# A change to a kernel

A Trainium2 kernel in Tile for eight cores. Each change is traced through the code before it is run; then its result is given, and at the end why.

## The inputs

From the reference program:

~~~python
kernel_name = 'mk_xattn_ffn_d1_seqx_r8_baec4b'
~~~

The reference program's inputs, by name, type and shape, before any split over the cores:

~~~text
x: bfloat16 [4, 256, 128]
ctx_1024: bfloat16 [4, 1601, 128]
L0_xattn_Wq: bfloat16 [128, 128]
L0_xattn_bq: bfloat16 [128]
L0_xattn_Wk: bfloat16 [128, 128]
L0_xattn_bk: bfloat16 [128]
L0_xattn_Wv: bfloat16 [128, 128]
L0_xattn_bv: bfloat16 [128]
L0_xattn_Wo: bfloat16 [128, 128]
L0_xattn_bo: bfloat16 [128]
L0_ffn_Wr: bfloat16 [8, 128]
L0_ffn_W1: bfloat16 [8, 128, 512]
L0_ffn_b1: bfloat16 [8, 512]
L0_ffn_Wo: bfloat16 [512, 128]
L0_ffn_bo: bfloat16 [128]
L0_ffn_gamma: bfloat16 [128]
L0_ffn_beta: bfloat16 [128]
~~~

## The kernel

This version passes the check below.

~~~python
from contextlib import ExitStack
from concourse import mybir
from concourse.masks import make_identity
A = mybir.AluOpType
AF = mybir.ActivationFunctionType
X = mybir.AxisListType.X
BF = mybir.dt.bfloat16
F32 = mybir.dt.float32
U32 = mybir.dt.uint32
NK = 1601
NC = 13
NKP = NC * 128
H = 16
TGT = 801.0
NCOUNT = 6
NG = 4
GS = 4
STAGGER = 0.75
def _method(g, p, i):
    if i == 3 and 1 <= p <= 3:
        return "A"
    if i < 2 and 1 <= p <= 4:
        return "M"
    return "D"
def input_shard_spec():
    return {
        "x": (("core_a", "core_b"), "hbm", None),
        "ctx_1024": (("core_a", "core_b"), None, None),
    }
def kernel(tc, ins, outs):
    nc = tc.nc
    with (
        ExitStack() as ES,
        tc.sbuf_pool(name="cst", bufs=1) as C,
        tc.sbuf_pool(name="work", bufs=1) as W,
        tc.sbuf_pool(name="rot", bufs=3) as R,
    ):
        zer = C.tile([128, 512], BF, name="zer")
        nc.vector.memset(zer[:], 0.0)
        ctx = C.tile([128, NC, 128], BF, name="ctx")
        nc.vector.memset(ctx[:, 12, :], 0.0)
        cin = ins["ctx_1024"][0]
        nc.sync.dma_start(out=ctx[:, 0:12, :], in_=cin[0:1536, :].rearrange("(p c) d -> p c d", c=12))
        xt = C.tile([128, 128], BF, name="xt")
        nc.scalar.dma_start(out=xt[:], in_=ins["x"][0])
        nc.sync.dma_start(out=ctx[0:65, 12, :], in_=cin[1536:1601, :])
        wraw = C.tile([128, 4, 128], BF, name="wraw")
        wnames = ["L0_xattn_Wk", "L0_xattn_Wq", "L0_xattn_Wv", "L0_xattn_Wo"]
        nc.scalar.dma_start(out=wraw[:, 0, :], in_=ins[wnames[0]][:, :])
        nc.sync.dma_start(out=wraw[:, 1, :], in_=ins[wnames[1]][:, :])
        bq = C.tile([128, 1], BF, name="bq")
        nc.sync.dma_start(out=bq[:], in_=ins["L0_xattn_bq"][:].rearrange("(p o) -> p o", o=1))
        nc.sync.dma_start(out=wraw[:, 2, :], in_=ins[wnames[2]][:, :])
        nc.sync.dma_start(out=wraw[:, 3, :], in_=ins[wnames[3]][:, :])
        wr = C.tile([8, 128], BF, name="wr")
        nc.sync.dma_start(out=wr[:], in_=ins["L0_ffn_Wr"][:, :])
        bcs = C.tile([128, 3, 128], BF, name="bcs")
        for i, n in enumerate(["L0_xattn_bv", "L0_ffn_gamma", "L0_ffn_beta"]):
            nc.sync.dma_start(out=bcs[:, i, :], in_=ins[n][:].rearrange("(o d) -> o d", o=1).broadcast_to([128, 128]))
        brow = C.tile([1, 2, 128], BF, name="brow")
        nc.sync.dma_start(out=brow[:, 0, :], in_=ins["L0_xattn_bo"][:].rearrange("(o d) -> o d", o=1))
        nc.sync.dma_start(out=brow[:, 1, :], in_=ins["L0_ffn_bo"][:].rearrange("(o d) -> o d", o=1))
        bcol = C.tile([128, 1], BF, name="bcol")
        nc.sync.dma_start(out=bcol[:], in_=ins["L0_xattn_bo"][:].rearrange("(p o) -> p o", o=1))
        b1 = C.tile([8, 512], BF, name="b1")
        nc.sync.dma_start(out=b1[:], in_=ins["L0_ffn_b1"][:, :])
        w1 = C.tile([128, 8, 512], BF, name="w1")
        nc.sync.dma_start(out=w1[:], in_=ins["L0_ffn_W1"].rearrange("e d i -> d e i"))
        wo2 = C.tile([128, 4, 128], BF, name="wo2")
        nc.sync.dma_start(out=wo2[:], in_=ins["L0_ffn_Wo"].rearrange("(c p) d -> p c d", p=128))
        idb = C.tile([128, 128], BF, name="idb")
        make_identity(nc, idb[:])
        hmf = C.tile([128, 16], F32, name="hmf")
        nc.gpsimd.memset(hmf[:], 1.0)
        nc.gpsimd.affine_select(out=hmf[:], in_=hmf[:], compare_op=A.is_ge, fill=0.0, base=0,
                                pattern=[[-8, 16]], channel_multiplier=1)
        nc.gpsimd.affine_select(out=hmf[:], in_=hmf[:], compare_op=A.is_ge, fill=0.0, base=7,
                                pattern=[[8, 16]], channel_multiplier=-1)
        mhalf = C.tile([128, 1], F32, name="mhalf")
        nc.vector.memset(mhalf[:], -0.5)
        mone = C.tile([128, 1], F32, name="mone")
        nc.vector.memset(mone[:], -1.0)
        ones = C.tile([128, 128], BF, name="ones")
        nc.vector.memset(ones[:], 1.0)
        hmb = C.tile([128, 16], BF, name="hmb")
        nc.vector.tensor_copy(hmb[:], hmf[:])
        negi = C.tile([128, 128], BF, name="negi")
        def layernorm_stats(src, eps, nm):
            st = W.tile([128, 6], F32, name=nm + "s")
            ag = W.tile([128, 2], F32, name=nm + "a")
            rs = W.tile([128, 1], F32, name=nm + "r")
            nc.vector.bn_stats(out=st[:], in_=src)
            nc.vector.bn_aggr(out=ag[:], in_=st[:])
            nc.vector.tensor_scalar(rs[:], ag[:, 1:2], eps, None, op0=A.add)
            nc.gpsimd.tensor_tensor(rs[:], rs[:], mhalf[:], op=A.pow)
            return ag, rs
        cT = C.tile([128, NKP], BF, name="cT")
        kT = C.tile([128, NKP], BF, name="kT")
        nc.vector.memset(kT[:, NK:NKP], 0.0)
        wT = C.tile([128, 4, 128], BF, name="wT")
        wkT, wqT, wvT, woT = (wT[:, i, :] for i in range(4))
        qT = W.tile([128, 128], BF, name="qT")
        qz = W.tile([128, 16, 128], BF, name="qz")
        kmean = W.tile([128, 1], F32, name="kmean")
        def head_mask(g, eng):
            eng.tensor_tensor(
                qz[:, 4 * g:4 * g + 4, :],
                qT[:].rearrange("p (o q) -> p o q", o=1).broadcast_to([128, 4, 128]),
                hmb[:, 4 * g:4 * g + 4].rearrange("p (h o) -> p h o", o=1).broadcast_to([128, 4, 128]), op=A.mult)
        with tc.psum_pool(name="pro", bufs=1) as PP:
            warm = PP.tile([128, 512], F32, name="warm")
            for i in range(7):
                nc.tensor.matmul(warm[:], zer[:, 0:128], zer[:], start=True, stop=True)
            mps = PP.tile([128, 512], F32, name="mps")
            for c in range(NC):
                nc.tensor.matmul(mps[:, 0:1], ctx[:, c, :], ones[:, 0:1], start=c == 0, stop=c == NC - 1)
            cps = [PP.tile([128, 1024], BF, name=f"cps{j}") for j in range(2)]
            for c in range(NC):
                nc.tensor.transpose(cps[c // 8][:, (c % 8) * 128:(c % 8 + 1) * 128], ctx[:, c, :], idb[:])
            wps = warm[:].bitcast(BF)
            nc.tensor.transpose(wps[:, 0:128], wraw[:, 0, :], idb[:])
            nc.vector.tensor_copy(wkT, wps[:, 0:128])
            nc.scalar.copy(cT[:, 0:512], cps[0][:, 0:512])
            nc.vector.tensor_copy(cT[:, 512:1024], cps[0][:, 512:1024])
            nc.scalar.copy(cT[:, 1024:1664], cps[1][:, 0:640])
            sums = W.tile([128, 1], F32, name="sums")
            nc.vector.tensor_copy(sums[:], mps[:, 0:1])
            mhl = W.tile([128, 2], BF, name="mhl")
            nc.vector.tensor_scalar(mhl[:, 0:1], sums[:], 1.0 / NK, None, op0=A.mult)
            nc.vector.scalar_tensor_tensor(mhl[:, 1:2], sums[:], 1.0 / NK, mhl[:, 0:1], op0=A.mult, op1=A.subtract)
            nc.tensor.matmul(mps[:, 2:4], wkT, mhl[:], start=True, stop=True)
            nkm = W.tile([128, 1], F32, name="nkm")
            nc.vector.tensor_reduce(kmean[:], mps[:, 2:4], axis=X, op=A.add)
            nc.vector.tensor_scalar(nkm[:], kmean[:], -1.0, None, op0=A.mult)
            ag, rs = layernorm_stats(xt[:], 1e-5, "l1")
            xn = W.tile([128, 128], BF, name="xn")
            nc.vector.tensor_scalar(xn[:], xt[:], ag[:, 0:1], rs[:, 0:1], op0=A.subtract, op1=A.mult)
            qps = PP.tile([128, 512], F32, name="qps")
            qpb = qps[:].bitcast(BF)
            nc.tensor.transpose(qpb[:, 0:128], wraw[:, 1, :], idb[:])
            nc.vector.tensor_copy(wqT, qpb[:, 0:128])
            nc.tensor.transpose(qpb[:, 128:256], xn[:], idb[:])
            xnT = W.tile([128, 128], BF, name="xnT")
            nc.vector.tensor_copy(xnT[:], qpb[:, 128:256])
            nc.tensor.matmul(qps[:, 256:384], wqT, xnT[:], start=True, stop=True)
            bqf = W.tile([128, 1], F32, name="bqf")
            nc.vector.tensor_copy(bqf[:], bq[:])
            nc.vector.tensor_scalar(qT[:], qps[:, 256:384], bqf[:, 0:1], 8.0 ** -0.5, op0=A.add, op1=A.mult)
            head_mask(0, nc.vector)
            for j, (lo, hi) in enumerate([(0, 512), (512, 1024), (1024, 1536), (1536, NK)]):
                kps = PP.tile([128, 512], F32, tag="kps", name="kps", bufs=3)
                nc.tensor.matmul(kps[:, 0:hi - lo], wkT, cT[:, lo:hi], start=True, stop=True)
                if j % 2 == 0:
                    nc.scalar.activation(kT[:, lo:hi], kps[:, 0:hi - lo], AF.Identity, bias=nkm[:, 0:1])
                else:
                    nc.vector.tensor_scalar(kT[:, lo:hi], kps[:, 0:hi - lo], kmean[:, 0:1], None, op0=A.subtract)
            for i in (2, 3):
                nc.tensor.transpose(wps[:, i * 128:(i + 1) * 128], wraw[:, i, :], idb[:])
            nc.vector.tensor_copy(wT[:, 2:4, :], wps[:, 256:512].rearrange("p (a b) -> p a b", a=2))
        PB = tc.psum_pool(name="big", bufs=3, reuse_waits="tile")
        PM = tc.psum_pool(name="misc", bufs=1, reuse_waits="tile")
        PB, PM = ES.enter_context(PB), ES.enter_context(PM)
        nc.vector.tensor_scalar(negi[:], idb[:], -1.0e30, None, op0=A.mult)
        y = C.tile([128, H, NK + 1], BF, name="y")
        negmask = [C.tile([128, NKP], BF, name=f"nm{i}") for i in range(4)]
        for m in negmask:
            nc.gpsimd.memset(m[:, NK:NKP], 0.0)
        def scores(g):
            for i in range(GS):
                h = g * GS + i
                for j in range(2):
                    lo, hi = (0, 1024) if j == 0 else (1024, NK)
                    yps = PB.tile([128, 1024], F32, tag="big", name="yps")
                    for a in range(lo, hi, 512):
                        b = min(hi, a + 512)
                        nc.tensor.matmul(yps[:, a - lo:b - lo], qz[:, h, :], kT[:, a:b], start=True, stop=True)
                    if g == 0 and j == 1:
                        nc.vector.tensor_copy(y[:, h, lo:hi], yps[:, 0:hi - lo])
                    else:
                        nc.scalar.copy(y[:, h, lo:hi], yps[:, 0:hi - lo])
        scores(0)
        head_mask(1, nc.vector)
        head_mask(2, nc.gpsimd)
        head_mask(3, nc.gpsimd)
        gps = PM.tile([128, 512], F32, tag="m", name="gps")
        for c in range(NC):
            nc.tensor.matmul(gps[:, 0:128], ctx[:, c, :], ctx[:, c, :], start=c == 0, stop=c == NC - 1)
        gram = W.tile([128, 128], BF, name="gram")
        nc.vector.tensor_scalar(gram[:], gps[:, 0:128], 1.0 / NK, None, op0=A.mult)
        t1p = PM.tile([128, 512], F32, tag="m", name="t1p")
        nc.tensor.matmul(t1p[:, 0:128], gram[:], wkT, start=True, stop=True)
        t1 = W.tile([128, 128], BF, name="t1")
        nc.vector.tensor_copy(t1[:], t1p[:, 0:128])
        cvp = PM.tile([128, 512], F32, tag="m", name="cvp")
        nc.tensor.matmul(cvp[:, 0:128], wkT, t1[:], start=True, stop=True)
        cvb = W.tile([128, 128], BF, name="cvb")
        nc.vector.tensor_tensor(cvb[:].rearrange("p (h d) -> p h d", d=8),
                                cvp[:, 0:128].rearrange("p (h d) -> p h d", d=8),
                                hmf[:].rearrange("p (h o) -> p h o", o=1).broadcast_to([128, 16, 8]), op=A.mult)
        qcp = PM.tile([128, 512], F32, tag="m", name="qcp")
        nc.tensor.matmul(qcp[:, 0:128], cvb[:], qT[:], start=True, stop=True)
        prod = W.tile([128, 128], BF, name="prod")
        nc.vector.tensor_tensor(prod[:], qcp[:, 0:128], qT[:], op=A.mult)
        s2p = PM.tile([128, 512], F32, tag="m", name="s2p")
        nc.tensor.matmul(s2p[:, 0:16], prod[:], hmb[:], start=True, stop=True)
        kmz = W.tile([128, 16], BF, name="kmz")
        nc.vector.tensor_scalar(kmz[:], hmf[:], kmean[:, 0:1], None, op0=A.mult)
        nc.tensor.matmul(s2p[:, 16:32], qT[:], kmz[:], start=True, stop=True)
        half = C.tile([128, 1], F32, name="half")
        nc.vector.memset(half[:], 0.5)
        sg = W.tile([128, 16], F32, name="sg")
        mu = W.tile([128, 16], F32, name="mu")
        nc.vector.tensor_copy(mu[:], s2p[:, 16:32])
        nc.vector.tensor_tensor(sg[:], mu[:], mu[:], op=A.mult)
        nc.vector.tensor_tensor(sg[:], s2p[:, 0:16], sg[:], op=A.subtract)
        nc.vector.tensor_scalar(sg[:], sg[:], 1e-30, None, op0=A.max)
        nc.gpsimd.tensor_tensor(sg[:], sg[:], half[:].broadcast_to([128, 16]), op=A.pow)
        vx = C.tile([128, NC, 16, 9], BF, name="vx")
        def values():
            nc.gpsimd.memset(vx[:, :, :, 8:9], 1.0)
            nc.gpsimd.memset(vx[64:128, 12, :, 8:9], 0.0)
            nc.gpsimd.memset(vx[64:65, 12, :, 8:9], 1.0)
            for j in range(2):
                n = 8 if j == 0 else 5
                vps = PB.tile([128, 1024], F32, tag="big", name="vps")
                for c in range(n):
                    cc = j * 8 + c
                    nc.tensor.matmul(vps[:, c * 128:(c + 1) * 128], cT[:, cc * 128:(cc + 1) * 128], wvT, start=True, stop=True)
                nc.scalar.copy(vx[:, j * 8:j * 8 + n, :, 0:8],
                               vps[:, 0:n * 128].rearrange("p (c h d) -> p c h d", c=n, h=16))
        iota = C.tile([128, 8], F32, name="iota")
        wom = W.tile([128, 8], BF, name="wom")
        lx = W.tile([128, 8], F32, name="lx")
        def router_prep():
            for e in range(8):
                nc.gpsimd.memset(iota[:, e:e + 1], float(e))
            idf = C.tile([128, 128], F32, name="idf")
            nc.gpsimd.tensor_scalar(idf[:], idb[:], 1.0, None, op0=A.mult)
            wrm = W.tile([8, 1], F32, name="wrm")
            nc.vector.tensor_reduce(wrm[:], wr[:], axis=X, op=A.add)
            nc.vector.tensor_scalar(wrm[:], wrm[:], 1.0 / 128, None, op0=A.mult)
            wrc = W.tile([8, 128], F32, name="wrc")
            nc.vector.tensor_scalar(wrc[:], wr[:], wrm[:, 0:1], None, op0=A.subtract)
            wrp = PM.tile([128, 512], F32, tag="m", name="wrp")
            nc.tensor.transpose(wrp[:, 0:8], wrc[:], idf[0:8, 0:8])
            wrT = W.tile([128, 8], F32, name="wrT")
            nc.vector.tensor_copy(wrT[:], wrp[:, 0:8])
            wof = W.tile([128, 128], F32, name="wof")
            nc.gpsimd.tensor_scalar(wof[:], wraw[:, 3, :], 1.0, None, op0=A.mult)
            womp = PM.tile([128, 512], F32, tag="m", name="womp")
            nc.tensor.matmul(womp[:, 0:8], wof[:], wrT[:], start=True, stop=True)
            nc.vector.tensor_copy(wom[:], womp[:, 0:8])
            xf = W.tile([128, 128], F32, name="xf")
            nc.gpsimd.tensor_scalar(xf[:], xt[:], 1.0, None, op0=A.mult)
            xtp = PM.tile([128, 512], F32, tag="m", name="xtp")
            nc.tensor.transpose(xtp[:, 0:128], xf[:], idf[:])
            xbT = W.tile([128, 128], F32, name="xbT")
            bcf = W.tile([128, 1], F32, name="bcf")
            nc.vector.tensor_copy(bcf[:], bcol[:])
            nc.vector.tensor_scalar(xbT[:], xtp[:, 0:128], bcf[:, 0:1], None, op0=A.add)
            lxp = PM.tile([128, 512], F32, tag="m", name="lxp")
            nc.tensor.matmul(lxp[:, 0:8], xbT[:], wrT[:], start=True, stop=True)
            nc.vector.tensor_copy(lx[:], lxp[:, 0:8])
        ops_ = PM.tile([128, 512], F32, tag="o", name="ops_")
        nc.tensor.matmul(ops_[:, 0:144], zer[:, 0:128], zer[:, 0:144], start=True, stop=False)
        st = []
        for g in range(NG):
            h0 = g * GS
            sl = W.tile([128, 2, 2, GS], F32, name=f"sl{g}")
            te = W.tile([128, 2, GS], F32, name=f"te{g}")
            nc.gpsimd.memset(te[:, 0, :], 0.0)
            nc.gpsimd.memset(sl[:, 0, 1, :], TGT + 0.39894 * NK)
            nc.gpsimd.memset(sl[:, 1, 1, :], TGT - 0.39894 * NK)
            nc.gpsimd.tensor_scalar(sl[:, 0, 0, :], sg[:, h0:h0 + GS], 1.0, None, op0=A.mult)
            nc.gpsimd.tensor_scalar(sl[:, 1, 0, :], sg[:, h0:h0 + GS], -1.0, None, op0=A.mult)
            st.append(dict(sl=sl, te=te,
                           mk=W.tile([128, 3, GS], F32, name=f"mk{g}"),
                           xx=W.tile([128, 2, 2, GS], F32, name=f"xx{g}"),
                           yy=W.tile([128, 2, 2, GS], F32, name=f"yy{g}"),
                           d=W.tile([128, 2, GS], F32, name=f"d{g}"),
                           u=W.tile([128, GS], F32, name=f"u{g}")))
        def finish(h):
            for j in range(2):
                n = 7 if j == 0 else 6
                fps = PB.tile([128, 1024], F32, tag="big", name="fps")
                for c in range(n):
                    cc = j * 7 + c
                    nc.tensor.matmul(fps[:, c * 128:(c + 1) * 128], kT[:, cc * 128:(cc + 1) * 128],
                                     qz[:, h, :], start=True, stop=False)
                    nc.tensor.matmul(fps[:, c * 128:(c + 1) * 128],
                                     negmask[h % 4][:, cc * 128:(cc + 1) * 128],
                                     negi[:], start=False, stop=True)
                pt = R.tile([128, 7, 128], BF, name="pt")
                nc.scalar.activation(pt[:, 0:n, :], fps[:, 0:n * 128].rearrange("p (c q) -> p c q", c=n), AF.Exp)
                for c in range(n):
                    cc = j * 7 + c
                    nc.tensor.matmul(ops_[:, h * 9:h * 9 + 9], pt[:, c, :], vx[:, cc, h, :],
                                     start=False, stop=False, skip_group_check=True)
        def count(g, p):
            te = st[g]["te"]
            ms = [i for i in range(GS) if _method(g, p, i) == "M"]
            if ms:
                acc = PM.tile([128, 512], F32, tag="m", name="acc")
            for k, i in enumerate(ms):
                mm = R.tile([128, NK], BF, name="mm", bufs=4)
                nc.vector.tensor_scalar(mm[:], y[:, g * GS + i, 0:NK], te[:, 0, i:i + 1], None, op0=A.is_lt)
                for c in range(26):
                    w = min(64, NK - c * 64)
                    nc.tensor.matmul(acc[:, k * 64:k * 64 + w], idb[:], mm[:, c * 64:c * 64 + w],
                                     start=c == 0, stop=c == 25)
            for i in range(GS):
                h = g * GS + i
                m = _method(g, p, i)
                if m == "A":
                    du = R.tile([128, NK], BF, name="adump", bufs=2)
                    sa = R.tile([128, 1], F32, name="sa")
                    nc.scalar.activation(du[:], y[:, h, 0:NK], AF.Sign, scale=-1.0, bias=te[:, 0, i:i + 1],
                                         accum_out=sa[:])
                    nc.gpsimd.tensor_scalar(te[:, 1, i:i + 1], sa[:], 0.5, 0.5 * NK, op0=A.mult, op1=A.add)
                elif m == "D":
                    du = R.tile([128, NK], BF, name="dump")
                    nc.vector.tensor_scalar(du[:], y[:, h, 0:NK], te[:, 0, i:i + 1], 0.0, op0=A.is_lt, op1=A.add,
                                            accum_out=te[:, 1, i:i + 1])
            if ms:
                nc.vector.tensor_reduce(te[:, 1, ms[0]:ms[-1] + 1],
                                        acc[:, 0:64 * len(ms)].rearrange("p (k w) -> p k w", w=64), axis=X, op=A.add)
        def update(g, last):
            s_ = st[g]
            sl, te, mk, xx, yy, d, u = (s_[k] for k in ("sl", "te", "mk", "xx", "yy", "d", "u"))
            v = nc.gpsimd
            b2 = lambda ap: ap.rearrange("p (k o) g -> p k o g", o=1).broadcast_to([128, 2, 2, GS])
            cb = te[:, 1:2, :].broadcast_to([128, 2, GS])
            v.tensor_scalar(mk[:, 0:3:2, :], cb, TGT, None, op0=A.is_ge)
            v.tensor_scalar(mk[:, 1, :], te[:, 1, :], TGT, None, op0=A.is_lt)
            v.tensor_tensor(xx[:], te[:].rearrange("p (o k) g -> p o k g", o=1).broadcast_to([128, 2, 2, GS]),
                            b2(mk[:, 0:2, :]), op=A.mult)
            v.tensor_tensor(yy[:], sl[:], b2(mk[:, 1:3, :]), op=A.mult)
            v.tensor_tensor(sl[:], xx[:], yy[:], op=A.add)
            if last:
                v.tensor_tensor(u[:], sl[:, 0, 1, :], sl[:, 1, 1, :], op=A.add)
                v.tensor_scalar(mk[:, 0, :], u[:], 2 * TGT, None, op0=A.is_le)
                v.tensor_scalar(mk[:, 1, :], u[:], 2 * TGT, None, op0=A.is_gt)
                v.tensor_tensor(xx[:], sl[:], b2(mk[:, 0:2, :]), op=A.mult)
                v.tensor_tensor(te[:], xx[:, 0], xx[:, 1], op=A.add)
            else:
                v.tensor_tensor(d[:], sl[:, 0], sl[:, 1], op=A.subtract)
                v.tensor_tensor(d[:, 1, :], d[:, 1, :], mone[:].broadcast_to([128, GS]), op=A.pow)
                v.tensor_scalar(u[:], sl[:, 1, 1, :], -TGT, None, op0=A.add)
                v.tensor_tensor(u[:], u[:], d[:, 0, :], op=A.mult)
                v.tensor_tensor(u[:], u[:], d[:, 1, :], op=A.mult)
                v.tensor_tensor(te[:, 0, :], sl[:, 1, 0, :], u[:], op=A.subtract)
        events = []
        for g in range(NG):
            if g:
                events.append((g * STAGGER - 1.0, g, -1))
            for p in range(NCOUNT + 1):
                events.append((p + g * STAGGER, g, p))
        for n, (_, g, p) in enumerate(sorted(events)):
            if p < 0:
                scores(g)
            elif p < NCOUNT:
                count(g, p)
                update(g, p == NCOUNT - 1)
            else:
                for i in range(GS):
                    h = g * GS + i
                    nc.vector.tensor_scalar(negmask[h % 4][:, 0:NK], y[:, h, 0:NK], st[g]["te"][:, 0, i:i + 1], None,
                                            op0=A.is_lt)
                    finish(h)
            if g == NG - 1 and p < 0:
                values()
                router_prep()
        nc.tensor.matmul(ops_[:, 0:144], zer[:, 0:128], zer[:, 0:144], start=False, stop=True)
        o3 = ops_[:, 0:144].rearrange("p (h e) -> p h e", e=9)
        rden = W.tile([128, 16, 1], F32, name="rden")
        nc.vector.reciprocal(rden[:], o3[:, :, 8:9])
        on = W.tile([128, 16, 8], F32, name="on")
        nc.vector.tensor_tensor(on[:], o3[:, :, 0:8], rden[:].broadcast_to([128, 16, 8]), op=A.mult)
        ob = W.tile([128, 128], BF, name="ob")
        nc.vector.tensor_tensor(ob[:], on[:].rearrange("p h d -> p (h d)"), bcs[:, 0, :], op=A.add)
        otp = PM.tile([128, 512], F32, tag="m", name="otp")
        otb = otp[:].bitcast(BF)[:, 0:128]
        nc.tensor.transpose(otb, ob[:], idb[:])
        oT = W.tile([128, 128], BF, name="oT")
        nc.vector.tensor_copy(oT[:], otb)
        aps = PM.tile([128, 512], F32, tag="m", name="aps")
        nc.tensor.matmul(aps[:, 0:128], oT[:], woT, start=True, stop=False)
        nc.tensor.matmul(aps[:, 0:128], ones[0:1, :], brow[:, 0, :], start=False, stop=True)
        lgp = PB.tile([128, 1024], F32, tag="big", name="lgp")
        nc.tensor.matmul(lgp[:, 0:8], oT[:], wom[:], start=True, stop=True)
        x2 = W.tile([128, 128], F32, name="x2")
        nc.vector.tensor_tensor(x2[:], aps[:, 0:128], xt[:], op=A.add)
        lg = W.tile([128, 8], F32, name="lg")
        nc.vector.tensor_tensor(lg[:], lgp[:, 0:8], lx[:], op=A.add)
        mx = W.tile([128, 8], F32, name="mx")
        nc.vector.max(out=mx[:], in_=lg[:])
        ix = W.tile([128, 8], U32, name="ix")
        nc.vector.max_index(out=ix[:], in_max=mx[:], in_values=lg[:])
        oh = W.tile([128, 8], BF, name="oh")
        nc.vector.tensor_scalar(oh[:], iota[:], ix[:, 0:1], None, op0=A.is_equal)
        ohp = PB.tile([128, 1024], F32, tag="big", name="ohp")
        for e in range(8):
            nc.tensor.matmul(ohp[:, e * 128:(e + 1) * 128], oh[:, e:e + 1].broadcast_to([128, 128]), idb[:],
                             start=True, stop=True)
        o8p = PM.tile([128, 512], F32, tag="m", name="o8p")
        o8b = o8p[:].bitcast(BF)[0:8, 0:128]
        nc.tensor.transpose(o8b, oh[:], idb[:])
        ohT = W.tile([8, 128], BF, name="ohT")
        nc.scalar.copy(ohT[:], o8b)
        ag2, rs2 = layernorm_stats(x2[:], 1e-5, "l2")
        hb = W.tile([128, 128], BF, name="hb")
        nc.vector.tensor_scalar(hb[:], x2[:], ag2[:, 0:1], rs2[:, 0:1], op0=A.subtract, op1=A.mult)
        hf = W.tile([128, 128], F32, name="hf")
        nc.gpsimd.tensor_scalar(hf[:], x2[:], ag2[:, 0:1], rs2[:, 0:1], op0=A.subtract, op1=A.mult)
        htp = PB.tile([128, 1024], BF, tag="big", name="htp")
        nc.tensor.transpose(htp[:, 0:128], hb[:], idb[:])
        hT = W.tile([128, 1, 128], BF, name="hT")
        nc.vector.tensor_copy(hT[:, 0, :], htp[:, 0:128])
        hm = W.tile([128, 8, 128], BF, name="hm")
        for j in range(2):
            nc.vector.tensor_tensor(hm[:, 4 * j:4 * j + 4, :],
                                    ohp[:, j * 512:(j + 1) * 512].rearrange("p (e q) -> p e q", e=4),
                                    hT[:].broadcast_to([128, 4, 128]), op=A.mult)
        ips = PM.tile([128, 512], F32, tag="m", name="ips")
        for c in range(4):
            for e in range(8):
                nc.tensor.matmul(ips[:, c * 128:(c + 1) * 128], w1[:, e, c * 128:(c + 1) * 128], hm[:, e, :],
                                 start=e == 0, stop=False)
            nc.tensor.matmul(ips[:, c * 128:(c + 1) * 128], b1[:, c * 128:(c + 1) * 128], ohT[:], start=False, stop=True)
        gl = W.tile([128, 4, 128], BF, name="gl")
        nc.scalar.activation(gl[:], ips[:].rearrange("p (c q) -> p c q", c=4), AF.Gelu)
        yps2 = PM.tile([128, 512], F32, tag="m", name="yps2")
        nc.tensor.matmul(yps2[:, 0:128], ones[0:1, :], brow[:, 1, :], start=True, stop=False)
        for c in range(4):
            nc.tensor.matmul(yps2[:, 0:128], gl[:, c, :], wo2[:, c, :], start=False, stop=c == 3)
        yf = W.tile([128, 128], F32, name="yf")
        nc.vector.tensor_tensor(yf[:], yps2[:, 0:128], hf[:], op=A.add)
        xb = W.tile([128, 128], F32, name="xb")
        nc.gpsimd.tensor_tensor(xb[:], x2[:], bcs[:, 2, :], op=A.add)
        ag3, rs3 = layernorm_stats(yf[:], 1e-12, "l3")
        z = W.tile([128, 128], F32, name="z")
        nc.vector.scalar_tensor_tensor(z[:], yf[:], ag3[:, 0:1], bcs[:, 1, :], op0=A.subtract, op1=A.mult)
        mine = W.tile([128, 128], BF, name="mine")
        nc.vector.scalar_tensor_tensor(mine[:], z[:], rs3[:, 0:1], xb[:], op0=A.mult, op1=A.add)
        every = W.tile([128, 8, 128], BF, name="every")
        with tc.collective(replica_groups=[list(range(8))], shared_outs=[every[:]], sems=1) as cc:
            (recv,) = cc.sems
            cc.remote_dma_broadcast_einops(every[:], mine[:], remote_sem=recv, repeat="R p f -> S p R f")
            cc.wait_inc(recv, 16, acquire=[every[:]])
        nc.sync.dma_start(out=outs[0].rearrange("b s d -> (b s) d").rearrange("(r p) d -> p r d", p=128), in_=every[:])
~~~

## The check

Each version is built for the chip and then run in the instruction-level simulator with its race detector on. The run must end, and the outputs must be finite and agree with the reference within bounds. A version can fail by a data race, a semaphore race, a deadlock, NaN or inf, wrong values, a read of memory that it has not written, or a refusal by the build. The simulator fills memory that was never written with NaN and refuses most reads of bytes that still belong to an earlier tile. Tile gives a tile its slot at its first write; tiles of one tag take their slots in the order in which the code first writes them, while other ready work may be reordered; a deadlock over slots is found when the kernel is built.

## Change 1, to the kernel above

~~~diff
--- before.py
+++ after.py
@@ -13,15 +13,10 @@
 H = 16
 TGT = 801.0
 NCOUNT = 6
-NG = 4
-GS = 4
-STAGGER = 0.75
-def _method(g, p, i):
-    if i == 3 and 1 <= p <= 3:
-        return "A"
-    if i < 2 and 1 <= p <= 4:
-        return "M"
-    return "D"
+GROUPS = [(0, 5), (5, 6), (11, 5)]
+STAGGER = 1.0
+ON_ACT = [[0, 0, 1, 2, 2, 1], [0, 1, 2, 2, 1, 0], [0, 1, 2, 1, 1, 0]]
+ON_PE = [[0, 2, 2, 2, 2, 2], [2, 2, 2, 2, 2, 2], [2, 2, 2, 2, 2, 2]]
 def input_shard_spec():
     return {
         "x": (("core_a", "core_b"), "hbm", None),
@@ -166,8 +161,7 @@
         for m in negmask:
             nc.gpsimd.memset(m[:, NK:NKP], 0.0)
         def scores(g):
-            for i in range(GS):
-                h = g * GS + i
+            for h in range(GROUPS[g][0], sum(GROUPS[g])):
                 for j in range(2):
                     lo, hi = (0, 1024) if j == 0 else (1024, NK)
                     yps = PB.tile([128, 1024], F32, tag="big", name="yps")
@@ -264,21 +258,16 @@
         ops_ = PM.tile([128, 512], F32, tag="o", name="ops_")
         nc.tensor.matmul(ops_[:, 0:144], zer[:, 0:128], zer[:, 0:144], start=True, stop=False)
         st = []
-        for g in range(NG):
-            h0 = g * GS
-            sl = W.tile([128, 2, 2, GS], F32, name=f"sl{g}")
-            te = W.tile([128, 2, GS], F32, name=f"te{g}")
+        for h0, n in GROUPS:
+            br = [W.tile([128, 2, n], F32, name=f"br{h0}_{k}") for k in range(3)]
+            lo, hi, te = br
             nc.gpsimd.memset(te[:, 0, :], 0.0)
-            nc.gpsimd.memset(sl[:, 0, 1, :], TGT + 0.39894 * NK)
-            nc.gpsimd.memset(sl[:, 1, 1, :], TGT - 0.39894 * NK)
-            nc.gpsimd.tensor_scalar(sl[:, 0, 0, :], sg[:, h0:h0 + GS], 1.0, None, op0=A.mult)
-            nc.gpsimd.tensor_scalar(sl[:, 1, 0, :], sg[:, h0:h0 + GS], -1.0, None, op0=A.mult)
-            st.append(dict(sl=sl, te=te,
-                           mk=W.tile([128, 3, GS], F32, name=f"mk{g}"),
-                           xx=W.tile([128, 2, 2, GS], F32, name=f"xx{g}"),
-                           yy=W.tile([128, 2, 2, GS], F32, name=f"yy{g}"),
-                           d=W.tile([128, 2, GS], F32, name=f"d{g}"),
-                           u=W.tile([128, GS], F32, name=f"u{g}")))
+            nc.gpsimd.memset(lo[:, 1, :], TGT - 0.39894 * NK)
+            nc.gpsimd.memset(hi[:, 1, :], TGT + 0.39894 * NK)
+            nc.gpsimd.tensor_scalar(lo[:, 0, :], sg[:, h0:h0 + n], -1.0, None, op0=A.mult)
+            nc.gpsimd.tensor_scalar(hi[:, 0, :], sg[:, h0:h0 + n], 1.0, None, op0=A.mult)
+            st.append(dict(lo=lo, hi=hi, te=te, d=W.tile([128, 2, n], F32, name=f"d{h0}"),
+                           pm=W.tile([128, n], U32, name=f"pm{h0}")))
         def finish(h):
             for j in range(2):
                 n = 7 if j == 0 else 6
@@ -298,78 +287,70 @@
                                      start=False, stop=False, skip_group_check=True)
         def count(g, p):
             te = st[g]["te"]
-            ms = [i for i in range(GS) if _method(g, p, i) == "M"]
-            if ms:
+            h0, n = GROUPS[g]
+            na, nm = ON_ACT[g][p], ON_PE[g][p]
+            if na:
+                sa = R.tile([128, 2], F32, name="sa")
+                for k in range(na):
+                    i = n - na + k
+                    du = R.tile([128, NK], BF, name="adump", bufs=2)
+                    nc.scalar.activation(du[:], y[:, h0 + i, 0:NK], AF.Sign, scale=-1.0, bias=te[:, 0, i:i + 1],
+                                         accum_out=sa[:, k:k + 1])
+            if nm:
                 acc = PM.tile([128, 512], F32, tag="m", name="acc")
-            for k, i in enumerate(ms):
-                mm = R.tile([128, NK], BF, name="mm", bufs=4)
-                nc.vector.tensor_scalar(mm[:], y[:, g * GS + i, 0:NK], te[:, 0, i:i + 1], None, op0=A.is_lt)
-                for c in range(26):
-                    w = min(64, NK - c * 64)
-                    nc.tensor.matmul(acc[:, k * 64:k * 64 + w], idb[:], mm[:, c * 64:c * 64 + w],
-                                     start=c == 0, stop=c == 25)
-            for i in range(GS):
-                h = g * GS + i
-                m = _method(g, p, i)
-                if m == "A":
-                    du = R.tile([128, NK], BF, name="adump", bufs=2)
-                    sa = R.tile([128, 1], F32, name="sa")
-                    nc.scalar.activation(du[:], y[:, h, 0:NK], AF.Sign, scale=-1.0, bias=te[:, 0, i:i + 1],
-                                         accum_out=sa[:])
-                    nc.gpsimd.tensor_scalar(te[:, 1, i:i + 1], sa[:], 0.5, 0.5 * NK, op0=A.mult, op1=A.add)
-                elif m == "D":
-                    du = R.tile([128, NK], BF, name="dump")
-                    nc.vector.tensor_scalar(du[:], y[:, h, 0:NK], te[:, 0, i:i + 1], 0.0, op0=A.is_lt, op1=A.add,
-                                            accum_out=te[:, 1, i:i + 1])
-            if ms:
-                nc.vector.tensor_reduce(te[:, 1, ms[0]:ms[-1] + 1],
-                                        acc[:, 0:64 * len(ms)].rearrange("p (k w) -> p k w", w=64), axis=X, op=A.add)
+                for i in range(nm):
+                    mm = R.tile([128, NK], BF, name="mm", bufs=4)
+                    nc.vector.tensor_scalar(mm[:], y[:, h0 + i, 0:NK], te[:, 0, i:i + 1], None, op0=A.is_lt)
+                    for c in range(26):
+                        w = min(64, NK - c * 64)
+                        nc.tensor.matmul(acc[:, i * 64:i * 64 + w], idb[:], mm[:, c * 64:c * 64 + w],
+                                         start=c == 0, stop=c == 25)
+            for i in range(nm, n - na):
+                du = R.tile([128, NK], BF, name="dump")
+                nc.vector.tensor_scalar(du[:], y[:, h0 + i, 0:NK], te[:, 0, i:i + 1], 0.0, op0=A.is_lt, op1=A.add,
+                                        accum_out=te[:, 1, i:i + 1])
+            if nm:
+                nc.vector.tensor_reduce(te[:, 1, 0:nm], acc[:, 0:64 * nm].rearrange("p (k w) -> p k w", w=64),
+                                        axis=X, op=A.add)
+            if na:
+                nc.vector.tensor_scalar(te[:, 1, n - na:n], sa[:, 0:na], 0.5, 0.5 * NK, op0=A.mult, op1=A.add)
         def update(g, last):
             s_ = st[g]
-            sl, te, mk, xx, yy, d, u = (s_[k] for k in ("sl", "te", "mk", "xx", "yy", "d", "u"))
-            v = nc.gpsimd
-            b2 = lambda ap: ap.rearrange("p (k o) g -> p k o g", o=1).broadcast_to([128, 2, 2, GS])
-            cb = te[:, 1:2, :].broadcast_to([128, 2, GS])
-            v.tensor_scalar(mk[:, 0:3:2, :], cb, TGT, None, op0=A.is_ge)
-            v.tensor_scalar(mk[:, 1, :], te[:, 1, :], TGT, None, op0=A.is_lt)
-            v.tensor_tensor(xx[:], te[:].rearrange("p (o k) g -> p o k g", o=1).broadcast_to([128, 2, 2, GS]),
-                            b2(mk[:, 0:2, :]), op=A.mult)
-            v.tensor_tensor(yy[:], sl[:], b2(mk[:, 1:3, :]), op=A.mult)
-            v.tensor_tensor(sl[:], xx[:], yy[:], op=A.add)
+            n = GROUPS[g][1]
+            lo, hi, te, d, pm = (s_[k] for k in ("lo", "hi", "te", "d", "pm"))
+            pmb = pm[:].rearrange("p (o g) -> p o g", o=1).broadcast_to([128, 2, n])
+            v = nc.vector
+            v.tensor_scalar(pm[:], te[:, 1, :], TGT, None, op0=A.is_ge)
+            v.copy_predicated(hi[:], pmb, te[:])
+            v.copy_predicated(te[:], pmb, lo[:])
+            lo, te = te, lo
             if last:
-                v.tensor_tensor(u[:], sl[:, 0, 1, :], sl[:, 1, 1, :], op=A.add)
-                v.tensor_scalar(mk[:, 0, :], u[:], 2 * TGT, None, op0=A.is_le)
-                v.tensor_scalar(mk[:, 1, :], u[:], 2 * TGT, None, op0=A.is_gt)
-                v.tensor_tensor(xx[:], sl[:], b2(mk[:, 0:2, :]), op=A.mult)
-                v.tensor_tensor(te[:], xx[:, 0], xx[:, 1], op=A.add)
+                v.tensor_tensor(d[:, 0, :], hi[:, 1, :], lo[:, 1, :], op=A.add)
+                v.tensor_scalar(pm[:], d[:, 0, :], 2 * TGT, None, op0=A.is_gt)
+                v.copy_predicated(hi[:], pmb, lo[:])
+                te = hi
             else:
-                v.tensor_tensor(d[:], sl[:, 0], sl[:, 1], op=A.subtract)
-                v.tensor_tensor(d[:, 1, :], d[:, 1, :], mone[:].broadcast_to([128, GS]), op=A.pow)
-                v.tensor_scalar(u[:], sl[:, 1, 1, :], -TGT, None, op0=A.add)
-                v.tensor_tensor(u[:], u[:], d[:, 0, :], op=A.mult)
-                v.tensor_tensor(u[:], u[:], d[:, 1, :], op=A.mult)
-                v.tensor_tensor(te[:, 0, :], sl[:, 1, 0, :], u[:], op=A.subtract)
-        events = []
-        for g in range(NG):
-            if g:
-                events.append((g * STAGGER - 1.0, g, -1))
-            for p in range(NCOUNT + 1):
-                events.append((p + g * STAGGER, g, p))
-        for n, (_, g, p) in enumerate(sorted(events)):
-            if p < 0:
-                scores(g)
-            elif p < NCOUNT:
+                v.tensor_tensor(d[:], hi[:], lo[:], op=A.subtract)
+                v.reciprocal(d[:, 1, :], d[:, 1, :])
+                v.scalar_tensor_tensor(d[:, 0, :], lo[:, 1, :], TGT, d[:, 0, :], op0=A.subtract, op1=A.mult)
+                v.tensor_tensor(d[:, 0, :], d[:, 0, :], d[:, 1, :], op=A.mult)
+                v.tensor_tensor(te[:, 0, :], lo[:, 0, :], d[:, 0, :], op=A.subtract)
+            s_["lo"], s_["te"] = lo, te
+        for g in range(1, len(GROUPS)):
+            scores(g)
+        values()
+        router_prep()
+        events = sorted((p + g * STAGGER, g, p) for g in range(len(GROUPS)) for p in range(NCOUNT + 1))
+        for _, g, p in events:
+            if p < NCOUNT:
                 count(g, p)
                 update(g, p == NCOUNT - 1)
-            else:
-                for i in range(GS):
-                    h = g * GS + i
-                    nc.vector.tensor_scalar(negmask[h % 4][:, 0:NK], y[:, h, 0:NK], st[g]["te"][:, 0, i:i + 1], None,
-                                            op0=A.is_lt)
-                    finish(h)
-            if g == NG - 1 and p < 0:
-                values()
-                router_prep()
+                continue
+            for i in range(GROUPS[g][1]):
+                h = GROUPS[g][0] + i
+                nc.vector.tensor_scalar(negmask[h % 4][:, 0:NK], y[:, h, 0:NK], st[g]["te"][:, 0, i:i + 1], None,
+                                        op0=A.is_lt)
+                finish(h)
         nc.tensor.matmul(ops_[:, 0:144], zer[:, 0:128], zer[:, 0:144], start=False, stop=True)
         o3 = ops_[:, 0:144].rearrange("p (h e) -> p h e", e=9)
         rden = W.tile([128, 16, 1], F32, name="rden")
~~~

### Trace

1. The diff, hunk by hunk.
   - Constants: `NG`, `GS` and `_method` go. `GROUPS = [(0, 5), (5, 6), (11, 5)]`, `STAGGER = 1.0`, `ON_ACT` and `ON_PE` come in.
   - `scores(g)`: the head loop becomes `range(GROUPS[g][0], sum(GROUPS[g]))`. It touches `qz`, `kT`, `y` and tag "big".
   - State: `sl`, `mk`, `xx`, `yy`, `u` are replaced by three `br` tiles per group (`lo`, `hi`, `te`) plus `d` and a U32 `pm`.
   - `count`: a run of heads on ScalarE at the group's end, a run on TensorE at its start, and VectorE between. It touches `sa` [128, 2], `adump`, `mm`, `dump`, and `acc` (tag "m").
   - `update`: moves to VectorE, with `copy_predicated`, `reciprocal`, and a swap of `lo` and `te`.
   - Events: `scores(1)`, `scores(2)`, `values()` and `router_prep()` now come before all counting.

2. Group coverage. The ranges are 0..4, 5..10 and 11..15, which is 16 heads, each once. The worst split has na = 2 and nm = 2 with n = 5 or 6, so `range(nm, n - na)` holds at least one head and no head is counted twice. Group 0 at p = 0 has na = nm = 0, so all five heads use `dump`. This closes.

3. Who writes the operand of `scores`? The stationary operand is `qz[:, h, :]`, in `nc.tensor.matmul(yps[:, a - lo:b - lo], qz[:, h, :], kT[:, a:b], start=True, stop=True)`. The only writer of `qz` is `head_mask(g, eng)`, into `qz[:, 4 * g:4 * g + 4, :]`. That function lies outside the diff, so its unit is still four heads per call.
   - In the prologue, `head_mask(0, nc.vector)` writes heads 0, 1, 2 and 3.
   - Next in program order comes `scores(0)`, followed by `head_mask(1, nc.vector)`, `head_mask(2, nc.gpsimd)` and `head_mask(3, nc.gpsimd)`. None of these lines is in a hunk.
   - Before the change `scores(0)` ran h = 0..3. Now it runs `range(0, 5)`, so h = 0, 1, 2, 3, 4.

4. First trips: h = 0, j = 0 reads `qz[:, 0, :]` with `kT` columns 0:512 and 512:1024, both written. h = 3 reads the last slice that `head_mask(0)` wrote. Last trip: h = 4 reads `qz[:, 4, :]`, which is the first slice of `head_mask(1)`. Could that write come first? It is traced after the read, so the dependency tracked between them is a write after a read: the write waits for the matmul. Reordering of ready work cannot turn the pair round.
   - Do the bytes hold anything? `qz` is a single tile of pool `work` with bufs=1, and no memset covers it. Its slot was taken at the first `head_mask`, so there is no earlier tile of that name in it. Columns 4*128 to 5*128 are unwritten at this read on every schedule.
   - The consequence: with NaN fill, the four matmuls of head 4 (columns 0:512, 512:1024, 1024:1536, 1536:1601) would all take unwritten stationary data, and `y[:, 4, :]` would be copied from their outputs. This is a read of memory never written, and nothing closes it.

5. The later groups: `scores(1)` covers heads 5..10 and `scores(2)` heads 11..15. Both are called after all four `head_mask` calls, so their `qz` slices are written. `finish(h)` for head 4 also reads after `head_mask(1)`. Only the one early read is exposed.

6. State and swap. Is every half of `br` written before it is read? `lo` and `hi` get both halves by GpSimd memset and tensor_scalar. `te[:, 0, :]` gets 0.0, and `te[:, 1, :]` is filled by `count` before `update`: D heads by `accum_out`, 0:nm by `tensor_reduce`, n - na:n by the scaling of `sa`. After `lo, te = te, lo`, the new `te` is the old `lo` buffer. Its half 0 is rewritten by the last subtract of `update`, and half 1 by the next `count`. The dictionary is refreshed by `s_["lo"], s_["te"] = lo, te`, and `count` rereads `st[g]["te"]`. This closes.

7. Values of `update`. Where the count is at least 801, `hi` takes `te` and `te` takes `lo`; elsewhere `te` stays. The swapped tile is therefore the new lower bracket. The step is lo - (clo - TGT)(hi - lo)/(chi - clo), with `reciprocal` in place of a power of -1. The start counts are 801 ± 638.7, and later ones keep chi ≥ 801 > clo, so the divisor is positive. On the last pass `hi` takes `lo` when chi + clo > 1602, matching the old `is_le`/`is_gt` choice. This closes.

8. Operands of the new instructions. `pm` is U32 and receives 0 or 1; `pmb` has shape [128, 2, n], the same as `hi[:]` and `te[:]`. All operands are in SBUF and start at partition 0, so the start-quadrant rule the Trainium skill gives for VectorE's two SBUF inputs, and the compiler's start-partition comparison that includes `CopyPredicated`, are met. The skill does not give the mask dtype rule, so a small doubt about the build stays.

9. PSUM in `count`. `acc` is one bank; head i uses columns 64i to 64i + 63, with `start=c == 0`. The Trainium skill's PSUM page says that a first matmul clears the bits of the whole bank but no data. Group i = 0 has finished its 26 matmuls before i = 1 starts, so its sum stands. At c = 25, w = 1601 - 1600 = 1. The reduce reads 0:128, all written. Banks: "big" 3 × 2, "m" 1, "o" 1, total 8. This closes.

10. `sa`. ScalarE writes column k for k < na, and the VectorE scaling reads `sa[:, 0:na]`. No unwritten column is read. `adump` keeps its two slots.

11. Slots and order. With scores, values and router now first, their "big" and "m" tiles and those of `count` and `finish` are still each consumed by code traced directly after them, so none of these tiles' releases depends on a later tile of its tag. `values()` still precedes every `finish`, so `vx` is written before use. No cycle appears.

12. Weighing. The regrouping of `scores` reaches head 4 one step before `head_mask(1, nc.vector)` writes it. The fault is certain on every schedule and sits early, before any count. The same bytes would give NaN in `y[:, 4, :]` if the read itself were let through, so a NaN report is the second candidate. A refusal of `copy_predicated` is a distant third. The forecast is a read of unwritten `qz`.

Verdict before the run: it reads memory that it has not written, or goes out of bounds (chance of passing: 4 in 100).

### Result

The version read memory that it had not written, or went out of bounds.

~~~text
concourse.bass_interp.WorkerFailure: Worker process crashed during simulation: 1 (exit code 1), 2 (exit code 1), 3 (exit code 1), 4 (exit code 1), 5 (exit code 1), 6 (exit code 1), 7 (exit code 1), 8 (exit code 1)
Worker 1 raised RuntimeError: Attempt to read data for sbuf tensor qz_158 (id: 29) accessed memory that's uninitialized
(The other workers' errors are in this exception's `raised`, and on stderr.)
~~~

## Trying a fix

Step 4 already found this fault. The message's `qz_158` is the tile `qz`: `scores(0)`, now five heads long, reads `qz[:, 4, :]` before `head_mask(1, nc.vector)` writes heads 4 to 7. The repair places that mask ahead of `scores(0)` and keeps the grouping.

~~~diff
--- before.py
+++ after.py
@@ -173,6 +173,6 @@
                     else:
                         nc.scalar.copy(y[:, h, lo:hi], yps[:, 0:hi - lo])
+        head_mask(1, nc.vector)
         scores(0)
-        head_mask(1, nc.vector)
         head_mask(2, nc.gpsimd)
         head_mask(3, nc.gpsimd)
~~~

Heads 0 to 7 are written before `scores(0)` reads heads 0 to 4, and all 16 before `scores(1)`. The inputs `qT` and `hmb` are ready by then. No tile, byte or PSUM bank is added; the total stays 8 banks. The remaining risk is a fault the early stop hid: the broadcast U32 mask of `copy_predicated`, or values moved by the new bracket arithmetic. Both look sound, so a pass is likely. Chance of passing: 87 in 100.

The patched version passed the check.

The run confirms that the swapped order lets `scores(0)` read written slices, and that the rest of change 1 passes; the patched version was not run on a chip. The patch cures the fault and keeps the whole change. It gives up having the copies of `scores(0)` traced on VectorE ahead of the second mask. The call could also stand in the prologue, right after `head_mask(0, nc.vector)`.

## Why change 1 failed

The deciding rule, that a read of unwritten memory is refused, comes from the stated check. In the kernel before the change `scores(0)` covered `range(GS)`, heads 0 to 3, exactly what `head_mask(0, nc.vector)` wrote; that equality protected it. By the code a chip would be harmed too: head 4's scores, and so its threshold search, would be built from whatever the SBUF bytes held (not run).

The trace in hindsight. The forecast was right. Steps 3 and 4 decided it, and both hold. Recounted: 16 heads over 5, 6 and 5; starting counts 801 ± 638.7; w = 1601 - 1600 = 1 at c = 25; PSUM 3 × 2 + 1 + 1 = 8 banks.

Step 8 left a doubt about the mask dtype of `copy_predicated`. The failing version got past the build into simulation, and the patched version, with only the `head_mask` move, passed, so that doubt is settled for the check. That pass also agrees with steps 7 and 9 to 11 for the simulator. No second fault showed.

To carry over. When a change regroups a loop that reads slices of a tile, compare the new bounds with the unit in which the unchanged producer writes those slices, and with what has been written by that point in program order.
